# Start-up of the conditioning stage: affine-weight load moved to the other DMA queue, and the first scaled activation chunk split between two engines

A Trainium2 kernel in raw Bass, reviewed for correctness before it was run.

## The reference

~~~python
import numpy as np
import jax
import jax.numpy as jnp
def _softmax(x, axis=-1):
    return jax.nn.softmax(x, axis=axis)
def _gelu(x):
    return jax.nn.gelu(x, approximate=True)
def _silu(x):
    return jax.nn.silu(x)
def _sigmoid(x):
    return jax.nn.sigmoid(x)
def _layernorm(x, axis=-1, eps=1e-05):
    m = jnp.mean(x, axis=axis, keepdims=True)
    v = jnp.var(x, axis=axis, keepdims=True)
    return (x - m) / jnp.sqrt(v + eps)
def _scatter_add(tgt, idx, src, axis=0):
    return tgt.at[idx].add(src)
def _segment_sum(src, seg, n):
    return jax.ops.segment_sum(src, seg, n)
kernel_name = 'mk_adaln_ffn_d1_seqx_r2_54912a'
def setup_inputs(seed: int=0):
    np.random.seed(seed)
    _w = jnp.asarray
    def _rec_inputs():
        import jax
        import jax.numpy as jnp
        _rk = jax.random.key(seed)
        x = -7.109e-05 + 0.9999 * jax.random.normal(jax.random.fold_in(_rk, 1), (8, 512, 512), jnp.float32)
        _lenS = 512 - jax.random.randint(jax.random.fold_in(_rk, 7), (8,), 0, max(1, 512 // 4) + 1, jnp.int32)
        _lenS2 = 512 - jax.random.randint(jax.random.fold_in(_rk, 8), (8,), 0, max(1, 512 // 4) + 1, jnp.int32)
        cond_512 = 0.0061147 + 1.02565 * jax.random.normal(jax.random.fold_in(_rk, 11), (8, 256), jnp.float32)
        return (x, cond_512)
    x, cond_512 = _rec_inputs()
    def _L0_cond_setup():
        import jax, jax.numpy as jnp
        import numpy as np
        W_DIM = 256
        CLAMP = 256.0
        key = jax.random.key(seed)
        ks = jax.random.split(key, 6)
        B, L, C = (8, 4096, 512)
        return {'x': jax.random.normal(ks[0], (B, L, C), dtype=jnp.float32), 'w': jax.random.normal(ks[1], (B, W_DIM), dtype=jnp.float32), 'weight': jax.random.normal(ks[2], (C, C), dtype=jnp.float32), 'bias': jax.random.normal(ks[3], (C,), dtype=jnp.float32), 'affine_w': jax.random.normal(ks[4], (C, W_DIM), dtype=jnp.float32), 'affine_b': jnp.ones((C,), dtype=jnp.float32)}
    _L0_cond_all = _L0_cond_setup()
    _L0_cond_in = {k: v for k, v in _L0_cond_all.items() if k in ('weight', 'bias', 'affine_w', 'affine_b')}
    del _L0_cond_all
    def _L0_ffn_setup():
        import jax, jax.numpy as jnp
        import numpy as np
        from math import ceil
        CAPACITY_FACTOR = 2.0
        MIN_CAPACITY = 4
        key = jax.random.key(seed)
        ks = jax.random.split(key, 4)
        B, S, D, Di, E = (4, 1024, 512, 2048, 8)
        x = jax.random.normal(ks[0], (B, S, D), dtype=jnp.float32)
        Wr = jax.random.normal(ks[1], (D, E), dtype=jnp.float32) * D ** (-0.5)
        W1 = jax.random.normal(ks[2], (E, D, Di), dtype=jnp.float32) * D ** (-0.5)
        b1 = jnp.zeros((E, Di), dtype=jnp.float32)
        W2 = jax.random.normal(ks[3], (E, Di, D), dtype=jnp.float32) * Di ** (-0.5)
        b2 = jnp.zeros((E, D), dtype=jnp.float32)
        return {'x': x, 'Wr': Wr, 'W1': W1, 'b1': b1, 'W2': W2, 'b2': b2}
    _L0_ffn_all = _L0_ffn_setup()
    _L0_ffn_in = {k: v for k, v in _L0_ffn_all.items() if k in ('Wr', 'W1', 'b1', 'W2', 'b2')}
    del _L0_ffn_all
    return {'x': x, 'cond_512': cond_512, 'L0_cond_weight': _L0_cond_in['weight'], 'L0_cond_bias': _L0_cond_in['bias'], 'L0_cond_affine_w': _L0_cond_in['affine_w'], 'L0_cond_affine_b': _L0_cond_in['affine_b'], 'L0_ffn_Wr': _L0_ffn_in['Wr'], 'L0_ffn_W1': _L0_ffn_in['W1'], 'L0_ffn_b1': _L0_ffn_in['b1'], 'L0_ffn_W2': _L0_ffn_in['W2'], 'L0_ffn_b2': _L0_ffn_in['b2']}
def reference(x, cond_512, L0_cond_weight, L0_cond_bias, L0_cond_affine_w, L0_cond_affine_b, L0_ffn_Wr, L0_ffn_W1, L0_ffn_b1, L0_ffn_W2, L0_ffn_b2):
    import jax
    import jax.numpy as jnp
    def _L0_cond_ref(x, w, weight, bias, affine_w, affine_b):
        import jax, jax.numpy as jnp
        import numpy as np
        W_DIM = 256
        CLAMP = 256.0
        B, L, C = x.shape
        gain = 1.0 / np.sqrt(W_DIM).astype(np.float32)
        styles = w @ (affine_w * gain).T + affine_b
        ws = weight[None, :, :] * styles[:, None, :]
        dcoefs = jax.lax.rsqrt(jnp.sum(ws * ws, axis=2) + 1e-08)
        xm = x * styles[:, None, :]
        y = jnp.einsum('blc,oc->blo', xm, weight)
        y = y * dcoefs[:, None, :]
        y = jnp.clip(y + bias, -CLAMP, CLAMP)
        return y
    def _L0_ffn_ref(x, Wr, W1, b1, W2, b2):
        import jax, jax.numpy as jnp
        import numpy as np
        from math import ceil
        CAPACITY_FACTOR = 2.0
        MIN_CAPACITY = 4
        B, S, D = x.shape
        E = Wr.shape[1]
        N = B * S
        k = max(MIN_CAPACITY, ceil(N * CAPACITY_FACTOR / E))
        xt = x.reshape(N, D)
        scores = jax.nn.softmax(xt @ Wr, axis=-1)
        G, idx = jax.lax.top_k(scores.T, k)
        X_in = xt[idx]
        h = jax.nn.gelu(jnp.einsum('ekd,edh->ekh', X_in, W1) + b1[:, None, :], approximate=False)
        X_e = jnp.einsum('ekh,ehd->ekd', h, W2) + b2[:, None, :]
        contrib = (G[..., None] * X_e).reshape(E * k, D)
        out = jnp.zeros((N, D), dtype=x.dtype).at[idx.reshape(-1)].add(contrib)
        return out.reshape(B, S, D)
    x = x + _L0_ffn_ref(_L0_cond_ref(x, cond_512, L0_cond_weight, L0_cond_bias, L0_cond_affine_w, L0_cond_affine_b), L0_ffn_Wr, L0_ffn_W1, L0_ffn_b1, L0_ffn_W2, L0_ffn_b2)
    return x
_drawn_inputs = setup_inputs
def setup_inputs(seed=0):
    import zlib
    import numpy as np
    out = dict(_drawn_inputs(seed))
    spreads = {'L0_cond_affine_b': (1.0, 0.2), 'L0_ffn_b1': (0.0, 0.272), 'L0_ffn_b2': (0.0, 0.1)}
    factors = {}
    for name, (base, spread) in spreads.items():
        noise = np.random.default_rng([zlib.crc32(name.encode()), seed]).standard_normal(out[name].shape)
        drawn = base * np.exp(spread * noise) if base else spread * noise
        out[name] = jnp.asarray(drawn.astype(out[name].dtype))
    for name, factor in factors.items():
        out[name] = (out[name] * factor).astype(out[name].dtype)
    return out
~~~

## The kernel before

This version passed the check below.

Parts that the change does not touch are left out, as marked.

~~~python
import concourse.bass as bass
from concourse import mybir
from contextlib import ExitStack
def adaln_moe_kernel(nc, x0T, xT, x, condT, WT, biasT, affWT, WrT, W1, b1T, W2, b2, out):
    f32 = mybir.dt.float32
    f32r = mybir.dt.float32r
    bf16 = mybir.dt.bfloat16
    i32 = mybir.dt.int32
    u32 = mybir.dt.uint32
    u16 = mybir.dt.uint16
    ALU = mybir.AluOpType
    ACT = mybir.ActivationFunctionType
    AX = mybir.AxisListType
    NB = 8
    NT = 32
    E = 8
    K = 1024
    NJ = 16
    NBLK = 2 * NJ
    NX = E - 1
    CLAMP = 256.0
    y_d = nc.dram_tensor("y_rows", (NT * 128, 1024), u16, kind="Internal").ap()
    s0_d = nc.dram_tensor("scores0", (NT * 128, 1), f32, kind="Internal").ap()
    tab_d = [nc.dram_tensor(f"slots{e}", (K, 2), i32, kind="Internal").ap() for e in range(2, E)]
    ctx = ExitStack()
    with ctx:
        def sb(name, shape, dt):
            return ctx.enter_context(nc.sbuf_tensor(name, shape, dt))
        def sem(name):
            return ctx.enter_context(nc.semaphore(name))
        KB = 1024
# ... lines 32 to 35 left out
        XT = at("XT", 0, [128, 7, 2, 2, 512], f32r)
        RG = at("RG", 56, [128, 2, 3584], f32r)
        RAW = at("RAW", 84, [128, 3, 4, 256], f32)
        ST = at("ST", 96, [128, 4, 256], f32)
        PU = at("PU", 100, [128, 4, 512], f32)
        H = at("H", 108, [128, 16, 1024], f32)
        XR = at("XR", 108, [128, 4, 1024], u16)
        XU = at("XU", 116, [128, 4, 8, 128], u16)
        XF = at("XF", 124, [128, 2, 512], f32)
# ... lines 45 to 47 left out
        WK = at("WK", 0, [128, 14, 2, 512], f32r)
        HK = at("HK", 108, [128, 16, 2, 512], f32r)
# ... lines 50 to 55 left out
        HS = at("HS", 148, [128, 3, 2, 512], f32r)
        HF = at("HF", 160, [128, 2, 512], f32)
        OB = at("OB", 164, [128, 4, 512], f32)
        BG0 = at("BG0", 132, [128, 4, 512], f32)
        XC = at("XC", 0, [128, 2, 2, 4, 512], f32r)
        YH = at("YH", 32, [128, 4, 512], f32r)
        YL = at("YL", 40, [128, 4, 512], f32r)
        WSQ = at("WSQ", 48, [128, 4, 512], f32)
        WHL = at("WHL", 56, [128, 2, 4, 512], f32r)
        RWZ = at("RWZ", 72, [128, 4, 240], f32r)
        YT = [at("YT0", 128, [128, 4, 512], f32), at("YT1", 136, [128, 4, 512], f32)]
# ... lines 67 to 70 left out
        TM = at("TM", 150.5, [128, 64, 4], bf16)
        thr1 = at("thr1", 151, [128, 1], i32)
        Sh = at("Sh", 151.25, [128, 28], bf16)
        GE = at("GE", 144, [128, 63, 28], bf16)
        GE4 = at("GE4", 151.5, [128, 4, 63], bf16)
        AWT = at("AWT", 152, [128, 2, 512], f32)[:, :, :]
        XB = [at(f"XB{i}", 156 + 8 * i, [128, 4, 512], f32)[:, :, :] for i in range(2)]
        B2 = sb("B2", [128, 2, 512], f32)
        RH = sb("RH", [128, 5, NT, 8], bf16)
        HM = sb("HM", [128, NT, 8], bf16)
        S = sb("S", [128, NT, E], f32)
        S2 = sb("S2", [128, 256], f32)
        slot = sb("slot", [128, NT, E], u32)
        VS = sb("VS", [128, NT, E, 2], i32)
        IG = sb("IG", [128, E - 2, 8, 2], u32)
        ident = sb("ident", [128, 128], f32)
        io128 = sb("io128", [128, 128], f32)
        BO = sb("BO", [128, 128], bf16)
        TRI = sb("TRI", [128, 128], bf16)
        b1 = sb("b1", [128, E * NJ], f32)
        idx = sb("idx", [128, 2, 8], u32)
        G = sb("G", [128, 2, 8], f32)
# ... lines 93 to 98 left out
        IR = sb("IR", [128, 128], f32r)
        RW = sb("RW", [128, 4, 2 * E], f32r)
        L1 = sb("L1", [128, 512], f32)
        PS = sb("PS", [128, 4 * E], f32)
        BOS = sb("BOS", [128, 128], bf16)
        KCB = sb("KCB", [128, 3], bf16)
# ... lines 105 to 107 left out
        affb = cin[:, 2 * NB:2 * NB + 4]
        sty = sb("sty", [128, 4, NB], f32)
        dco = sb("dco", [128, 4, NB], f32)
        pidx = sb("pidx", [128, 1], f32)
# ... lines 112 to 117 left out
        SC = OB[:, :, :].rearrange("p c n -> p (c n)")
# ... lines 119 to 124 left out
        XW = XF[:, :, :].rearrange("p a n -> p (a n)")
# ... lines 126 to 147 left out
        TT = early([11, 8], i32)
        C0 = early([8], i32)
        CN = early([8, 8], i32)
# ... lines 151 to 157 left out
        ON = early([128], bf16)
        OS = early([128], bf16)
        DT = early([128], bf16)
# ... lines 161 to 166 left out
        OHT = OH0[:, :, :, :].rearrange("p q k n -> p q (k n)").rearrange("p q (n k) -> p q n k", k=8)
        V = sb("V", [128, 5, 2, NT], bf16)
# ... lines 169 to 171 left out
        PC, PB, PD, PA = 0, 1, 2, 3
        BBt = ctx.enter_context(nc.psum_tensor("BBt", [128, 4, 512], f32))
        Pt = ctx.enter_context(nc.psum_tensor("Pt", [128, 4, 512], f32))
        BB = [BBt[:, i, :] for i in range(4)]
        TB, IB = Pt[:, 0, :], Pt[:, 1, :]
        AB = [Pt[:, 2, :], Pt[:, 3, :]]
# ... lines 178 to 181 left out
        YP = [WSQ[:, :, :].rearrange("p c n -> p (c n)").bitcast(u16).rearrange("p (t k n) -> p t k n", t=4, k=8),
# ... lines 183 to 201 left out
        PROD = {1: (1, 1), 2: (2, 2), 3: (6, 0), 4: (0, 6), 5: (3, 4), 6: (4, 5), 7: (5, 3)}
# ... lines 203 to 208 left out
        XFB = XF[:, :, :].rearrange("p a (b n) -> p (a b) n", b=2)
# ... lines 210 to 225 left out
        OL = PU[:, 0, :]
        def raw_released(eng, u):
# ... lines 228 to 230 left out
            else:
                eng.wait_ge(s_v2l, 16 * n + 2 * (k - 8) + 2)
        s_c = {n: sem(f"s_c_{n}") for n in ("aff", "aff2", "cond", "small", "bias", "b1")}
        s_one = sem("s_one")
        s_wt = [sem(f"s_wt{c}") for c in range(4)]
        s_x0 = [sem(f"s_x0{c}") for c in range(4)]
        s_x = [sem(f"s_x{i}") for i in range(2)]
        s_id = sem("s_id")
# ... lines 239 to 286 left out
        s_V = sem("s_V")
        s_v = sem("s_v")
        s_p = sem("s_p")
        s_R = sem("s_R")
# ... lines 291 to 323 left out
        s_P = {i: sem(f"s_P{i}") for i in range(1, 8)}
        s_cp1 = sem("s_cp1")
        s_u2 = sem("s_u2")
        s_u3 = sem("s_u3")
        s_cc = sem("s_cc")
        s_c12 = sem("s_c12")
        s_gdb = sem("s_gdb")
        s_gca = sem("s_gca")
        s_v2h = sem("s_v2h")
        s_v2l = sem("s_v2l")
        s_hh = sem("s_hh")
        s_hlo = sem("s_hlo")
        s_Bc = sem("s_Bc")
        s_th = sem("s_th")
        s_tl = sem("s_tl")
        s_yt = sem("s_yt")
        s_xhr = sem("s_xhr")
        s_xht = sem("s_xht")
        s_xlr = sem("s_xlr")
        s_xlt = sem("s_xlt")
        s_T = sem("s_T")
        s_gat = [sem(f"s_gat{i}") for i in range(4)]
        s_xh = sem("s_xh")
        s_tr = sem("s_tr")
        s_rdy = sem("s_rdy")
        s_xl = sem("s_xl")
        s_b2 = [sem(f"s_b2{i}") for i in range(2)]
        block = ctx.enter_context(nc.Block(no_gpsimd_drain=True))
        @block.sync
        def _(eng):
            eng.dma_start(AWT[:, :, 0:128], affWT[:, :, 0:128]).then_inc(s_c["aff"], 16)
            for c in range(4):
                eng.dma_start(WTraw[:, c, :], WT[c]).then_inc(s_wt[c], 16)
                eng.dma_start(XB[0][:, c, :], x0T[c]).then_inc(s_x0[c], 16)
                if c == 0:
                    eng.dma_start(AWT[:, :, 128:512], affWT[:, :, 128:512]).then_inc(s_c["aff2"], 16)
            eng.dma_start(XB[1], xT[1]).then_inc(s_x[1], 16)
            eng.dma_start(biasc[:, :], biasT).then_inc(s_c["bias"], 16)
            eng.dma_start(wr[:, :, :], WrT).then_inc(s_c["small"], 16)
            eng.dma_start(b1[:, :], b1T).then_inc(s_c["b1"], 16)
            def load_w1(i):
                if i >= 3:
                    eng.wait_ge(s_w1l, i - 2)
                eng.dma_start(W1R[:, i % 3, :], W1[0, i % NJ]).then_inc(s_raw1[i % 3], 16)
            def load_w2(i):
                if i >= 3:
                    eng.wait_ge(s_w2l, i - 2)
                eng.dma_start(W2R[:, i % 3, :], W2[0, i % NJ]).then_inc(s_raw2[i % 3], 16)
            def load_raw(u):
                e, k = 1 + u // 16, u % 16
                if u >= 3:
                    raw_released(eng, u - 3)
                else:
                    eng.wait_ge(s_w1l, NBLK)
                    eng.wait_ge(s_w2l, NBLK - 2 + u)
                dst = RAW[:, u % 3, :, :].rearrange("p b n -> p (b n)")
                if k < 8:
                    eng.dma_start(dst[:, 0:512], W1[e, 2 * k + 1]).then_inc(s_raw[u % 3], 16)
                    eng.dma_start(dst[:, 512:1024], W1[e, 2 * k]).then_inc(s_raw[u % 3], 16)
                else:
                    eng.dma_start(dst[:, 0:512], W2[e, 2 * k - 16]).then_inc(s_raw[u % 3], 16)
# ... lines 385 to 405 left out
            for b in range(2, NB):
                eng.wait_ge(s_xmh, 4 * (b - 1))
                eng.wait_ge(s_xml, 4 * (b - 1))
                eng.dma_start(XB[b % 2], xT[b]).then_inc(s_x[b % 2], 16)
                if b >= 3:
                    y_rows(b - 3)
# ... lines 412 to 460 left out
        def _(eng):
# ... lines 462 to 499 left out
            eng.iota(T64[:, :], pattern=[[1, 64]], base=0, channel_multiplier=0).then_inc(s_gp64, 1)
            for g, n in ((0, slice(0, 16)), (1, slice(16, 28))):
                eng.wait_ge(s_S, g + 1)
                eng.tensor_copy(Sh[:, n].bitcast(u16), S[:, n, 0:1].bitcast(u16)[:, :, 1]).then_inc(s_gp64, 1)
# ... lines 504 to 597 left out
        def _(eng):
            def xm_hi(b, cs):
# ... lines 600 to 602 left out
                for c in cs:
                    eng.activation(XC[:, b % 2, 0, c, :], XB[b % 2][:, c, :], ACT.Copy,
                                   scale=sty[:, c, b:b + 1]).then_inc(s_xmh, 1)
            def evac(b, o):
                eng.wait_ge(s_cp, 4 * b + o + 1)
                if b >= 2:
                    eng.wait_ge(s_yl, 4 * (b - 1))
                eng.activation(YT[b % 2][:, o, :], BB[o][:, :], ACT.Identity,
                               scale=dco[:, o, b:b + 1], bias=biasc[:, o:o + 1]).then_inc(s_ce, 1)
            def y_hi(b, c):
                if b and c == 0:
                    eng.wait_ge(s_rp, b)
                eng.wait_ge(s_cl, 4 * b + c + 1)
                eng.activation(YH[:, c, :], YT[b % 2][:, c, :], ACT.Copy).then_inc(s_yh, 1)
            def upper(b, c):
                if b >= 2 and c == 0:
                    for t in range(4):
                        eng.wait_ge(s_rt[t], 16 * (b - 1))
                eng.wait_ge(s_cl, 4 * b + c + 1)
                eng.activation(planes(b, 0, c), words(b, c)[:, :, :, 1], ACT.Copy).then_inc(s_pu, 1)
            def l1(g):
                eng.wait_ge(s_rp, (4, 7)[g])
                if g:
                    eng.wait_ge(s_lt, 1)
                eng.activation(L1[:, :], (TB, IB)[g], ACT.Copy).then_inc(s_l1, 1)
            def exps(g):
                n = (16, 12, 4)[g]
                eng.wait_ge(s_lg, g + 1)
                eng.activation(ex[:, 0:n, :], lg[:, 0:n, :], ACT.Exp).then_inc(s_ex, 1)
            eng.dma_start(cin[:, :], condT).then_inc(s_c["cond"], 16)
            for c in range(4):
                eng.wait_ge(s_wt[c], 16)
                eng.activation(wt(0, c), WTraw[:, c, :], ACT.Copy).then_inc(s_wth, 1)
                eng.wait_ge(s_sty, c + 1)
                eng.wait_ge(s_x0[c], 16)
                eng.activation(XC[:, 0, 0, c, :], XB[0][:, c, :], ACT.Copy,
                               scale=sty[:, c, 0:1]).then_inc(s_xmh, 1)
                eng.activation(WSQ[:, c, :], WTraw[:, c, :], ACT.Square).then_inc(s_wsq, 1)
            xm_hi(1, (0, 1, 2, 3))
            eng.wait_ge(s_c["small"], 16)
            eng.activation(RW[:, :, 0:E], wr[:, :, :], ACT.Copy).then_inc(s_wr, 1)
            eng.wait_ge(s_id, 1)
            eng.activation(IR[:, :], ident[:, :], ACT.Copy).then_inc(s_idr, 1)
            eng.wait_ge(s_dvv, 1)
            eng.activation(dsq[:, :, :], dv[:, :, :], ACT.Sqrt).then_inc(s_dsq, 1)
            eng.wait_ge(s_wr, 2)
            eng.wait_ge(s_rz, 1)
            eng.activation(RWZ[:, :, 112:112 + 2 * E], asf(RW[:, :, :]), ACT.Copy).then_inc(s_wr, 1)
            eng.wait_ge(s_dco, 1)
            eng.wait_ge(s_c["bias"], 16)
            for b in range(NB):
                evac(b, 0)
                if b:
                    upper(b - 1, 2)
                    upper(b - 1, 3)
                evac(b, 1)
                if b in (4, 7):
                    l1(b // 5)
                if 0 < b < NB - 1:
                    xm_hi(b + 1, (0, 1))
                evac(b, 2)
                if b == 0:
                    evac(b, 3)
                for c in range(3):
                    y_hi(b, c)
                if 0 < b < NB - 1:
# ... lines 669 to 679 left out
            for c in range(4):
                eng.activation(planes(NB - 1, 1, c), words(NB - 1, c)[:, :, :, 0], ACT.Copy).then_inc(s_pl, 1)
            def w1_hi(i):
                eng.wait_ge(s_raw1[i % 3], 16 * (i // 3 + 1))
                if i >= 3:
                    eng.wait_ge(s_A, i - 2)
                eng.activation(W1S[:, i % 3, 0, :], W1R[:, i % 3, :], ACT.Copy).then_inc(s_w1h, 1)
            def w2_hi(i):
                eng.wait_ge(s_raw2[i % 3], 16 * (i // 3 + 1))
                if i >= 3:
                    eng.wait_ge(s_B, i - 2)
                elif i < 3:
                    eng.wait_ge(s_cp, 4 * NB)
                eng.activation(W2S[:, i % 3, 0, :], W2R[:, i % 3, :], ACT.Copy).then_inc(s_w2h, 1)
            def row_upper(r):
                eng.wait_ge(s_gat[r], 16)
                eng.activation(row_halves(r)[:, :, 1], XR[:, r, 0:512], ACT.Copy).then_inc(s_it, 1)
            def turned_hi(t):
                eng.wait_ge(s_tr, t + 1)
                eng.activation(XT0[0][:, 0, :, 128 * t:128 * t + 128], turned(t), ACT.Copy).then_inc(s_xh, 1)
            def x_upper(r):
                eng.wait_ge(s_xt[r % 4], 16 * (r // 4))
# ... lines 702 to 710 left out
                eng.activation(halves(r)[:, :, 1], XU[:, r % 4, 0:4, :].rearrange("p c n -> p (c n)"),
                               ACT.Copy).then_inc(s_it, 1)
            def x_hi(n):
                eng.wait_ge(s_it, n + 1)
                eng.wait_ge(s_il, n + 1)
                t = n % 4
                eng.activation(XT0[n // 4][:, 0, :, 128 * t:128 * t + 128],
                               XF[:, n % 2, :].rearrange("p (c n) -> p c n", c=4), ACT.Copy).then_inc(s_xh, 1)
            def xp_hi(M):
                n, q = M // 4, slice(128 * (M % 4), 128 * (M % 4) + 128)
                eng.wait_ge(s_il, 10 + 2 * M)
                eng.wait_ge(s_it, 10 + 2 * M)
# ... lines 723 to 729 left out
                eng.activation(XT[:, 0:3, 0, :, q], XFB[:, 1:4, :].rearrange("p b (k n) -> p b k n", k=2),
                               ACT.Copy).then_inc(s_xhr, 1)
                eng.wait_ge(s_T, M + 1)
                eng.activation(XT[:, 3:7, 0, :, q], TT4[:, :, :].rearrange("p b (k n) -> p b k n", k=2),
                               ACT.Copy).then_inc(s_xht, 1)
            def hi_raw(g):
                n, u = g // 8, g + 8 * (g // 8)
# ... lines 737 to 745 left out
                else:
                    eng.wait_ge(s_P[2], g - 1)
                eng.activation(wslot(g)[:, 0, 0:3, :], RAW[:, u % 3, 1:4, :], ACT.Copy).then_inc(s_whr, 1)
            def hi_S(g):
                eng.wait_ge(s_sS, g + 1)
                if g % 8 >= 2:
                    eng.wait_ge(s_P[3], g - 1)
                eng.activation(wslot(g)[:, 0, 3:7, :], ST[:, :, :], ACT.Copy).then_inc(s_whs, 1)
            def copy_p1(g):
                eng.wait_ge(s_P[1], g + 1)
                if g:
                    eng.wait_ge(s_u3, g)
                eng.activation(P1C, (Pt, BBt)[g % 2][:, PA, :], ACT.Copy).then_inc(s_cp1, 1)
            def hidden_bias(j):
                return b1[:, NJ + j:NJ + j + 1]
# ... lines 761 to 773 left out
            def chunk_hi(jj):
# ... lines 775 to 783 left out
                eng.activation(wk(jj)[:, 0, :], RAW[:, u % 3, :, :].rearrange("p b n -> p (b n)")
                               [:, 512 * (j % 2):512 * (j % 2) + 512], ACT.Copy).then_inc(s_v2h, 1)
                eng.wait_ge(s_gdb, 8 * n + j // 2 + 1)
                eng.wait_ge(s_gca, 8 * n + j // 2 + 1)
                eng.activation(hslot(j)[:, 0, :], H[:, j, :], ACT.Copy).then_inc(s_hh, 1)
            def tail_hi(j):
                eng.wait_ge(s_hlo, 16 * (NX - 1) + j + 1)
                eng.activation(hk(j)[:, 0, :], H[:, j, 384:512], ACT.Copy).then_inc(s_th, 1)
            def gated_bias(n, t):
                e = n + 1
                if t == 0:
# ... lines 795 to 797 left out
                    else:
                        eng.wait_ge(s_ig, 16 * (e - 1))
                eng.activation(bg(n, t), B2[:, e % 2, :], ACT.Copy, scale=gate(e, t)).then_inc(s_bg, 1)
            eng.wait_ge(s_cst, 5)
            eng.activation(gtab[:, :], gtab[:, :], ACT.Gelu)
            w1_hi(0)
            w1_hi(1)
            eng.wait_ge(s_hm, 1)
            eng.activation(RH0[:, 0], HM0, ACT.Copy, scale=pidx[:, 0:1]).then_inc(s_R, 1)
            row_upper(0)
            row_upper(1)
# ... lines 809 to 814 left out
            for i in range(NBLK):
# ... lines 816 to 822 left out
                if i == 0:
                    eng.wait_ge(s_c["b1"], 16)
                eng.activation(HF[:, i % 2, :], AB[i % 2][:, :], ACT.Gelu, bias=bias)
                eng.activation(HS[:, i % 3, 0, :], AB[i % 2][:, :], ACT.Gelu, bias=bias).then_inc(s_g, 1)
# ... lines 827 to 841 left out
            for t in range(4):
                eng.activation(BG0[:, t, :], B2[:, 0, :], ACT.Copy, scale=G[:, 0, 4 + t:5 + t]).then_inc(s_bg, 1)
            for n in range(NX):
                for k in range(8):
# ... lines 846 to 866 left out
                        tail_hi(j - 1)
                        if j >= 8:
                            gated_bias(n, j - 8)
                    elif j >= 14:
                        eng.wait_ge(s_hlo, 16 * n + 2 * j - 16)
                        for t in range(4):
                            gated_bias(n, 4 * (j - 14) + t)
                if n + 1 < NX:
                    hi_raw(8 * n + 8)
                    hi_S(8 * n + 8)
                else:
                    tail_hi(15)
        @block.vector
        def _(eng):
            chain = [0]
            def link(ins):
                chain[0] += 1
                ins.then_inc(s_v, 1)
                eng.wait_ge(s_v, chain[0])
            eng.memset(ones[:, :], 1.0).then_inc(s_one, 1)
            eng.wait_ge(s_c["cond"], 16)
            def style(c):
                eng.wait_ge(s_sp, c + 1)
                eng.scalar_tensor_tensor(sty[:, c, :], (TB, IB, *AB)[c][:, 0:8], 1.0 / 16.0,
                                         affb[:, c:c + 1].broadcast_to([128, NB]), ALU.mult, ALU.add).then_inc(s_sty, 1)
            def xm_lo_chunk(b, c):
                eng.wait_ge(s_xmh, 4 * b + c + 1)
                eng.scalar_tensor_tensor(XC[:, b % 2, 1, c, :], XB[b % 2][:, c, :], sty[:, c, b:b + 1],
                                         asf(XC[:, b % 2, 0, c, :]), ALU.mult, ALU.subtract).then_inc(s_xml, 1)
            style(0)
            for c in range(4):
                eng.wait_ge(s_wth, c + 1)
                eng.tensor_tensor(wt(1, c), WTraw[:, c, :], asf(wt(0, c)), ALU.subtract).then_inc(s_wtl, 1)
                if c == 0:
                    style(1)
                xm_lo_chunk(0, c)
                if c == 0:
                    style(2)
                if c == 1:
                    style(3)
                    eng.wait_ge(s_sty, 4)
                    eng.tensor_tensor(sty2[:, :, :], sty[:, :, :], sty[:, :, :], ALU.mult).then_inc(s_sty, 1)
            def xm_lo(b, cs):
                eng.wait_ge(s_x[b % 2], 16 * ((b + 1) // 2))
                for c in cs:
                    xm_lo_chunk(b, c)
            xm_lo(1, (0, 1, 2, 3))
            eng.wait_ge(s_cst, 15)
            link(eng.tensor_scalar(Jm[:, :], Jt[:, :], 7, None, ALU.bitwise_and))
            link(eng.tensor_scalar(BO[:, :], Jm[:, :], 0.0, None, ALU.is_equal))
            link(eng.scalar_tensor_tensor(TRI[:, :], Jt[:, :], 128.0, BO[:, :], ALU.is_gt, ALU.mult))
            link(eng.tensor_scalar(BOS[:, :], BO[:, :], 2.0 ** 64, None, ALU.mult))
            eng.tensor_scalar(ON[:, :], Jt[:, :], 128.0, None, ALU.is_ge)
            eng.tensor_scalar(DT[:, :], Jt[:, :], 128.0, None, ALU.is_lt)
            eng.wait_ge(s_gp64, 1)
            eng.memset(M64[:, :], 0.0)
            eng.memset(TT[:, 10, :], 0)
            link(eng.tensor_scalar(T64[:, :], T64[:, :], 24, None, ALU.logical_shift_left))
            eng.tensor_copy(TM[:, :, :].bitcast(u16), T64[:, :, None].bitcast(u16)[:, :, 1:2].broadcast_to([128, 64, 4]))
            eng.tensor_copy(pidx[:, :], V[:, 0, 0, 0:1])
            eng.memset(sw0[:, :, :], 0.0)
# ... lines 928 to 936 left out
            link(eng.reciprocal(dr[:, :, :], dsq[:, :, :]))
            link(eng.scalar_tensor_tensor(de[:, :, :], dv[:, :, :], -0.5, dr[:, :, :], ALU.mult, ALU.mult))
            link(eng.tensor_tensor(de[:, :, :], de[:, :, :], dr[:, :, :], ALU.mult))
            eng.scalar_tensor_tensor(dco[:, :, :], de[:, :, :], 1.5, dr[:, :, :], ALU.add,
                                     ALU.mult).then_inc(s_dco, 1)
            def clip(b, o):
                eng.wait_ge(s_ce, 4 * b + o + 1)
# ... lines 944 to 956 left out
            def at_least(g, done):
                n = slice(0, 16) if g == 0 else slice(16, NT - 4)
                w = (4, 3)[g]
                eng.wait_ge(s_gp64, g + 2)
# ... lines 961 to 963 left out
            def counted():
                eng.wait_ge(s_v, chain[0])
                with nc.allow_low_precision(reason="counts up to 32 are exact"):
                    eng.tensor_reduce(cnt64[:, 0, 0:63], GE[:, :, 0:16], AX.X, ALU.add).then_inc(s_c64, 1)
            def softmax(g):
# ... lines 969 to 981 left out
                eng.tensor_tensor(S[:, 16 * g:16 * g + n, :], ex[:, 0:n, :],
                                  rs[:, 0:n, None].broadcast_to([128, n, E]), ALU.mult).then_inc(s_S, 1)
            for b in range(NB):
                clip(b, 0)
# ... lines 986 to 1008 left out
                if b == 5:
                    at_least(0, s_v)
                    chain[0] += 1
                    counted()
# ... lines 1013 to 1021 left out
            link(eng.reciprocal(rs[:, 0:4], sm[:, 0:4]))
            last = eng.tensor_tensor(S0[:, NT - 4:NT], ex[:, 0:4, 0], rs[:, 0:4], ALU.mult)
            link(last)
            eng.tensor_tensor(GE4[:, :, :], S0[:, NT - 4:NT, None].broadcast_to([128, 4, 63]),
                              T64f[:, None, 1:64].broadcast_to([128, 4, 63]), ALU.is_ge).then_inc(s_cnt0, 1)
            eng.tensor_tensor(S[:, NT - 4:NT, :], ex[:, 0:4, :],
                              rs[:, 0:4, None].broadcast_to([128, 4, E]), ALU.mult).then_inc(s_S, 1)
            eng.tensor_copy(S0[:, 0:NT - 4], S[:, 0:NT - 4, 0])
            C0f, CNf = C0[:, :].bitcast(f32), CN[:, :, :].bitcast(f32)
# ... lines 1031 to 1034 left out
            for r in range(1, 9):
# ... lines 1036 to 1040 left out
                eng.tensor_tensor(CN[:, :, :], C0[:, :, None].broadcast_to([128, 8, 8]),
                                  TT[:, m + 1:m + 2, :].broadcast_to([128, 8, 8]), ALU.bitwise_or).then_inc(s_v, 1)
                chain[0] += 1
                eng.wait_ge(s_pc0, r + 1)
                eng.wait_ge(s_v, chain[0])
                link(eng.tensor_tensor(CNf[:, 1:8, :], (IB, AB[0])[r % 2][:, 0:7, None].broadcast_to([128, 7, 8]),
                                       CNf[:, 1:8, :], ALU.min))
# ... lines 1048 to 1051 left out
            link(eng.tensor_tensor_scan(sc0[:, :], AB[1][:, 0:2 * NT], sw0.rearrange("p k t -> p (k t)"), 0.0,
                                        ALU.add, ALU.add))
            link(eng.tensor_tensor(sw0[:, :, :], sc0.rearrange("p (k t) -> p k t", k=2), mge[:, :, :], ALU.mult))
            link(eng.scalar_tensor_tensor(sl0[:, :], sw0[:, 0, :], -1.0, sw0[:, 1, :], ALU.add, ALU.add))
            eng.tensor_scalar(slo0[:, :], sl0[:, :], 127, None, ALU.bitwise_and)
# ... lines 1057 to 1066 left out
            def count(n):
# ... lines 1068 to 1074 left out
                for k in range(4):
                    last = eng.tensor_scalar(cnext[:, :, k], cand[:, :], k * (step >> 2), None, ALU.bitwise_or)
                last.then_inc(s_v, 1)
                chain[0] += 1
            def select(n):
                eng.wait_ge(s_pc, n + 1)
                eng.wait_ge(s_v, chain[0])
                link(eng.tensor_tensor(cnextf[:, 1:4, :], (IB, TB)[n % 2][:, 0:3, None].broadcast_to([128, 3, 4]),
                                       cnextf[:, 1:4, :], ALU.min))
                link(eng.tensor_reduce(candf, cnextf.rearrange("p i j -> p j i"), AX.X, ALU.max))
            thr = candf[:, 0:1]
            def ranks():
                for h in range(2):
                    q = slice(128 * h, 128 * h + 128)
                    eng.tensor_scalar(mg[:, q], S2[:, q], thr, None, ALU.is_gt, ALU.add, accum_out=r1[:, h:h + 1])
                    last = eng.tensor_scalar(me[:, q], S2[:, q], thr, None, ALU.is_equal, ALU.add,
# ... lines 1091 to 1093 left out
                for h in range(2):
                    q = slice(128 * h, 128 * h + 128)
                    eng.tensor_tensor_scan(sg[:, q], mg[:, q], mg[:, q], 0.0, ALU.add, ALU.max)
                    last = eng.tensor_tensor_scan(se[:, q], me[:, q], me[:, q], 0.0, ALU.add, ALU.max)
                link(last)
            def offsets():
                eng.wait_ge(s_off, 1)
                for h in range(2):
                    q = slice(128 * h, 128 * h + 128)
                    eng.scalar_tensor_tensor(sa[:, q], sg[:, q], IB[:, h:h + 1], mg[:, q], ALU.add, ALU.mult)
                    eng.scalar_tensor_tensor(sbq[:, q], se[:, q], IB[:, 2 + h:3 + h], me[:, q],
                                             ALU.add, ALU.mult).then_inc(s_slot, 1)
            def slots():
                eng.wait_ge(s_slt, 1)
# ... lines 1108 to 1126 left out
            def build_rhs(e):
# ... lines 1128 to 1138 left out
                if e:
                    eng.tensor_tensor(RH[:, :, :, :], V[:, :, 1, :, None].broadcast_to([128, 5, NT, 8]),
                                      HM[:, None, :, :].broadcast_to([128, 5, NT, 8]), ALU.mult).then_inc(s_R, 1)
                else:
                    eng.tensor_tensor(RH0[:, 1], V[:, 1, 0:1, :].broadcast_to([128, 8, NT]), HM0,
                                      ALU.mult).then_inc(s_R, 1)
            def build_oh(e, q):
                if e:
# ... lines 1147 to 1210 left out
            def xp_lo(M):
                q = slice(128 * (M % 4), 128 * (M % 4) + 128)
                eng.wait_ge(s_xhr, M + 1)
                eng.tensor_tensor(XT[:, 0:3, 1, :, q], XFB[:, 1:4, :].rearrange("p b (k n) -> p b k n", k=2),
# ... lines 1215 to 1219 left out
            def sums(g):
# ... lines 1221 to 1228 left out
                first = chain[0]
                eng.tensor_tensor(ST[:, 0, :], r[:, 0, :], r[:, 1, :], ALU.add).then_inc(s_v, 1)
                eng.tensor_tensor(ST[:, 2, :], r[:, 0, :], r[:, 2, :], ALU.subtract)
                eng.wait_ge(s_v, first)
                link(eng.tensor_tensor(ST[:, 1, :], ST[:, 0, :], r[:, 2, :], ALU.subtract))
                eng.tensor_tensor(ST[:, 3, :], r[:, 3, :], ST[:, 1, :], ALU.subtract).then_inc(s_sS, 1)
# ... lines 1235 to 1276 left out
            def evac(n, t):
# ... lines 1278 to 1284 left out
                eng.scalar_tensor_tensor(ob(n, t), (Pt, BBt)[t // 4][:, t % 4, :], gate(e, t),
                                         add, ALU.mult, ALU.add).then_inc(s_ob, 1)
            def evac_add():
                eng.wait_ge(s_b2[0], 16)
# ... lines 1289 to 1294 left out
            def evac_mul(t):
                eng.wait_ge(s_g0, 16 * 8)
                eng.wait_ge(s_ev, t + 1)
                eng.tensor_scalar(OB[:, t, :], OB[:, t, :], G[:, 0, t:t + 1], None, ALU.mult).then_inc(s_ob, 1)
            def evac_second(t):
                if t == 0:
# ... lines 1301 to 1306 left out
                eng.scalar_tensor_tensor(OB[:, t, :], BB[t][:, :], G[:, 0, 4 + t:5 + t], BG0[:, t, :],
                                         ALU.mult, ALU.add).then_inc(s_ob, 1)
            w1_lo(0)
            w1_lo(1)
# ... lines 1311 to 1405 left out
        def _(eng):
# ... lines 1407 to 1412 left out
            def style(c):
                for k in range(2):
                    last = mm((TB, IB, *AB)[c][:, 0:8], AWT[:, k, 128 * c:128 * c + 128], cT[:, k, :],
                              start=(k == 0), stop=(k == 1))
                    if c == 0 and k == 0:
                        busy(1)
                last.then_inc(s_sp, 1)
            def demod(o, c):
                if o == 0:
                    eng.wait_ge(s_wsq, c + 1)
                    if c == 0:
                        eng.wait_ge(s_sty, 5)
                mm((TB, IB, *AB)[o][:, 64:64 + NB], WSQ[:, c, 128 * o:128 * o + 128], sty2[:, c, :],
                   start=(c == 0), stop=(c == 3)).then_inc(s_dp, 1)
            def cond(b, o, cs):
                if b and cs[0] == 0:
                    eng.wait_ge(s_ce, 4 * (b - 1) + o + 1)
                for c in cs:
                    if o == 0:
                        eng.wait_ge(s_xmh, 4 * b + c + 1)
                        eng.wait_ge(s_xml, 4 * b + c + 1)
                    for n, (a, d) in enumerate(((0, 0), (0, 1), (1, 0))):
                        last = mm(BB[o][:, :], wt(a, c)[:, 128 * o:128 * o + 128], XC[:, b % 2, d, c, :],
                                  start=(c == 0 and n == 0), stop=(c == 3 and n == 2))
                if cs[-1] == 3:
                    last.then_inc(s_cp, 1)
            def cond0(c):
                order = [(o, a, d) for a, d in ((0, 0), (1, 0), (0, 1)) for o in range(4)]
                if c == 3:
                    order = [(o, a, d) for o in range(4) for a, d in ((0, 0), (1, 0), (0, 1))]
                eng.wait_ge(s_xmh, c + 1)
                for n, (o, a, d) in enumerate(order):
                    if c == 0 and n in (4, 8):
                        eng.wait_ge(s_c["aff2"], 16)
                        style(n // 4)
                    if c == 1 and n == 0:
                        style(3)
                    if a == 1:
                        eng.wait_ge(s_wtl, c + 1)
                    if d == 1:
                        eng.wait_ge(s_xml, c + 1)
                    last = mm(BB[o][:, :], wt(a, c)[:, 128 * o:128 * o + 128], XC[:, 0, d, c, :],
                              start=(c == 0 and a == 0 and d == 0), stop=(c == 3 and d == 1))
                    if c == 3 and d == 1:
                        last.then_inc(s_cp, 1)
                    if c == 2:
                        demod(n % 4, n // 4)
                if c == 2:
                    for o in range(4):
                        demod(o, 3)
            def router(b):
                if b == 0:
                    eng.wait_ge(s_wr, 3)
                    eng.wait_ge(s_dvv, 1)
                lo = 112 - 32 * (b % 4)
                for c in range(4):
                    eng.wait_ge(s_yh, 4 * b + c + 1)
                    eng.wait_ge(s_yl, 4 * b + c + 1)
                    for n, Y in enumerate((YH, YL)):
                        last = mm((TB, IB)[b // 4], RWZ[:, c, lo:lo + 128], Y[:, c, :],
                                  start=(b % 4 == 0 and c == 0 and n == 0), stop=(b in (3, 6) and c == 3 and n == 1))
                last.then_inc(s_rp, 1)
# ... lines 1475 to 1487 left out
            def router_t(g):
# ... lines 1489 to 1494 left out
                last.then_inc(s_lt, 1)
            eng.wait_ge(s_c["aff"], 16)
            eng.wait_ge(s_c["cond"], 16)
            style(0)
            busy(3)
# ... lines 1500 to 1601 left out
            def A_pair(i, t):
                eng.wait_ge(s_xh, t + 2)
                eng.wait_ge(s_w1h, i + 1)
                eng.wait_ge(s_w1l, i + 1)
                q = slice(128 * t, 128 * t + 256)
                order = [(c, a, 0) for c in range(4) for a in range(2)] + [(c, 0, 1) for c in range(4)]
                for n, (c, a, d) in enumerate(order):
# ... lines 1609 to 1770 left out
_OUT = (8, 512, 512)
def kernel(x, cond_512, L0_cond_weight, L0_cond_bias, L0_cond_affine_w, L0_cond_affine_b, L0_ffn_Wr,
# ... lines 1773 to 1800 left out
    args = {n: nc.dram_tensor(f"in_{n}", a.shape, f32, kind="ExternalInput").ap() for n, a in arrays.items()}
    out = nc.dram_tensor("out_0", (4096, 512), f32, kind="ExternalOutput").ap()
# ... lines 1803 to 1806 left out
~~~

## The change

The change shortens the path to the first conditioning matmul. The first 128 columns of the affine weights are now loaded from the ScalarE queue beside the conditioning input, so the sync queue starts at once on the weight and activation chunks. The scaling of chunk 0 of batch 0 is split: ScalarE produces columns 0 to 255 of the high part and VectorE produces columns 256 to 511 with a per-partition multiply by the same style column. TensorE then waits for both halves before `cond0(0)`.

~~~diff
--- before.py
+++ after.py
@@ -350,9 +350,8 @@
         s_b2 = [sem(f"s_b2{i}") for i in range(2)]
         block = ctx.enter_context(nc.Block(no_gpsimd_drain=True))
         @block.sync
         def _(eng):
-            eng.dma_start(AWT[:, :, 0:128], affWT[:, :, 0:128]).then_inc(s_c["aff"], 16)
             for c in range(4):
                 eng.dma_start(WTraw[:, c, :], WT[c]).then_inc(s_wt[c], 16)
                 eng.dma_start(XB[0][:, c, :], x0T[c]).then_inc(s_x0[c], 16)
                 if c == 0:
@@ -629,14 +628,16 @@
                 n = (16, 12, 4)[g]
                 eng.wait_ge(s_lg, g + 1)
                 eng.activation(ex[:, 0:n, :], lg[:, 0:n, :], ACT.Exp).then_inc(s_ex, 1)
             eng.dma_start(cin[:, :], condT).then_inc(s_c["cond"], 16)
+            eng.dma_start(AWT[:, :, 0:128], affWT[:, :, 0:128]).then_inc(s_c["aff"], 16)
             for c in range(4):
                 eng.wait_ge(s_wt[c], 16)
                 eng.activation(wt(0, c), WTraw[:, c, :], ACT.Copy).then_inc(s_wth, 1)
                 eng.wait_ge(s_sty, c + 1)
                 eng.wait_ge(s_x0[c], 16)
-                eng.activation(XC[:, 0, 0, c, :], XB[0][:, c, :], ACT.Copy,
+                n = slice(0, 512 if c else 256)
+                eng.activation(XC[:, 0, 0, c, n], XB[0][:, c, n], ACT.Copy,
                                scale=sty[:, c, 0:1]).then_inc(s_xmh, 1)
                 eng.activation(WSQ[:, c, :], WTraw[:, c, :], ACT.Square).then_inc(s_wsq, 1)
             xm_hi(1, (0, 1, 2, 3))
             eng.wait_ge(s_c["small"], 16)
@@ -893,8 +894,10 @@
                 eng.wait_ge(s_xmh, 4 * b + c + 1)
                 eng.scalar_tensor_tensor(XC[:, b % 2, 1, c, :], XB[b % 2][:, c, :], sty[:, c, b:b + 1],
                                          asf(XC[:, b % 2, 0, c, :]), ALU.mult, ALU.subtract).then_inc(s_xml, 1)
             style(0)
+            eng.wait_ge(s_x0[0], 16)
+            link(eng.tensor_scalar(XC[:, 0, 0, 0, 256:512], XB[0][:, 0, 256:512], sty[:, 0, 0:1], None, ALU.mult))
             for c in range(4):
                 eng.wait_ge(s_wth, c + 1)
                 eng.tensor_tensor(wt(1, c), WTraw[:, c, :], asf(wt(0, c)), ALU.subtract).then_inc(s_wtl, 1)
                 if c == 0:
@@ -1440,8 +1443,10 @@
                 order = [(o, a, d) for a, d in ((0, 0), (1, 0), (0, 1)) for o in range(4)]
                 if c == 3:
                     order = [(o, a, d) for o in range(4) for a, d in ((0, 0), (1, 0), (0, 1))]
                 eng.wait_ge(s_xmh, c + 1)
+                if c == 0:
+                    eng.wait_ge(s_v, 1)
                 for n, (o, a, d) in enumerate(order):
                     if c == 0 and n in (4, 8):
                         eng.wait_ge(s_c["aff2"], 16)
                         style(n // 4)
~~~

## The check

The check is the build for the chip, then a run in the instruction-level simulator with its race detector on. The run must end, and the outputs must be finite and agree with the reference within bounds. The ways it can end:

A. it passes
B. a data race: two accesses to the same memory (SBUF, PSUM or DRAM) that nothing orders, a PSUM bank conflict among them
C. a semaphore race: a wait that different increments can meet, or an increment or clear that is not ordered with a wait and can change what the wait sees
D. deadlock or hang: instructions wait on each other for ever, whether the build finds the cycle, the simulator stops, or the run times out
E. NaN or inf turns up in an output or on the way
F. wrong values: finite, but they differ from the reference by more than the check allows
G. a read of memory that was never written or still holds another tile's data, or an access out of bounds
H. the build refuses the kernel: no space, an operand or instruction that the hardware rules do not allow, or a check of the builder such as low-precision accumulation
I. the chip stops the program with an error

## The review, before the run

**`sty[:, 0, 0:1]`, the place of least trust.** `style(0)` on VectorE writes `sty[:, 0, :]` with a `scalar_tensor_tensor` that increments `s_sty` to 1. The next VectorE compute instruction is the new `tensor_scalar(XC[:, 0, 0, 0, 256:512], ..., sty[:, 0, 0:1], None, ALU.mult)`, which reads that column as its pointer scalar.

The only wait between them is `eng.wait_ge(s_x0[0], 16)`. That semaphore counts a DMA issued by sync with no dependence on `style(0)`, so its completion says nothing about the style write. `link` wraps the new instruction, so its increment and wait come after the read. They protect the result and not the input.

Program order on VectorE is not enough. The Trainium skill's VectorE page says the drain between ops does not make a same-engine read-after-write safe. Its measured case is a `[P,1]` value used as the next op's per-partition scalar, read stale in every trial.

The rest of the kernel obeys this rule:
- Before `sty2`, VectorE waits on its own `s_sty` with `eng.wait_ge(s_sty, 4)`.
- ScalarE waits `s_sty >= c + 1` before it uses `sty` as a scale.
- `xm_lo_chunk` waits `s_xmh`, which ScalarE raises only after its own `s_sty` wait, so it is ordered transitively.
- Dependent VectorE chains use `link`.

The new read has none of these. An `eng.wait_ge(s_sty, 1)` before it would close the gap. A race detector that follows semaphores has no edge between the write and this read.

**XC chunk 0.** ScalarE writes columns 0:256 and VectorE writes 256:512, which are disjoint. TensorE waits `s_xmh >= 1` and `s_v >= 1`, covering both halves. `xm_lo_chunk(0, 0)` reads all 512 columns after `s_xmh >= 1` and after `link`'s wait on `s_v`, so both halves are ordered for it. The later overwrite for batch 2 follows TensorE's use of batch 0, presumably through a wait in the unshown lines of `xm_hi`. Safe.

**XB[0].** The new read waits `s_x0[0] >= 16`. The reload for b=2 waits `s_xmh >= 4` and `s_xml >= 4`. The `s_xml` increments come from VectorE after `link` has confirmed the new instruction, so the read precedes the reload. Safe.

**`s_v` counts.** The new `link` is the first use: `chain[0]` becomes 1, `s_v` becomes 1, and later links shift together because they use `chain[0]`. TensorE's literal 1 matches. Only VectorE instructions are seen to increment it. A literal wait on `s_v` in an unshown line would now be off by one, but none is visible.

**AWT load.** The same slice raises the same semaphore once, to 16, and TensorE waits for `s_c["aff"]`. The `aff2` load covers columns 128:512, which do not overlap. ScalarE can issue plain DMAs, as it already does for `cin`. Safe.

**Deadlock.** `style(0)` on TensorE needs only the two loads and the `memset` of `ones` that opens VectorE's block. VectorE then needs `s_x0[0]`, and ScalarE needs `s_wt[0]`, `s_sty >= 1` and `s_x0[0]`. TensorE's `cond0(0)` needs those two results and issues `style(1)` after four matmuls, which VectorE reaches after its first `wtl`. No cycle.

**Build rules and numerics.** A `tensor_scalar` with a pointer scalar and a `None` second operand already appears in `evac_mul`, and VectorE already writes f32r tiles. The low part subtracts the stored high part, so any small rounding difference between engines is absorbed. The local name `n` in the ScalarE block is rebound by its later loops and is harmless.

**Wrong values or unwritten reads.** A stale read would find `sty` still unwritten. The race detector should report the unordered pair first.

Chances: A 8%, B 85%, C 1%, D 1%, E 1%, F 1%, G 1%, H 2%, I 0%.

Forecast: B.

## The result

The version failed with a data race.

~~~text
RaceCondition: Single-core race (core 0)
READ(sty) without proper synchronization with prior op WRITE(sty) which is DVE instruction #2, but this READ is only synchronized with DVE instructions through #1.
Prior Instruction I-4836 : DVE TensorScalarPtr wait:S[s_sp]>=1 out=[dt.float32@sty_set:[[32, 128], [1, 8]]] in=[dt.float32@Pt_set:[[2048, 128], [1, 8]], 0.0625, dt.float32@cin_set+16:[[20, 128], [0, 8]]] op0=AluOpType.mult reverse0=False op1=AluOpType.add reverse1=False apply_transpose=False is_tensor_scalar_addr=False is_scalar_tensor_tensor=True is_tensor_tensor_scan=False negate_second_output=False  update:S[s_sty]++1
Current Instruction I-4838 : DVE TensorScalarPtr wait:S[s_x00]>=16 out=[dt.float32r@XC_74_set+256:[[8192, 128], [1, 256]]] in=[dt.float32@XB0_92_set+256:[[2048, 128], [1, 256]], dt.float32@sty_set:[[32, 128], [1, 1]]] op0=AluOpType.mult reverse0=False op1=AluOpType.bypass reverse1=False apply_transpose=False is_tensor_scalar_addr=False is_scalar_tensor_tensor=False is_tensor_tensor_scan=False negate_second_output=False  update:S[s_v]++1
~~~

## The repair

A later version passed the same check. Against the failing version:

~~~diff
--- before.py
+++ after.py
@@ -890,18 +890,19 @@
                 eng.wait_ge(s_sp, c + 1)
                 eng.scalar_tensor_tensor(sty[:, c, :], (TB, IB, *AB)[c][:, 0:8], 1.0 / 16.0,
                                          affb[:, c:c + 1].broadcast_to([128, NB]), ALU.mult, ALU.add).then_inc(s_sty, 1)
             def xm_lo_chunk(b, c):
                 eng.wait_ge(s_xmh, 4 * b + c + 1)
                 eng.scalar_tensor_tensor(XC[:, b % 2, 1, c, :], XB[b % 2][:, c, :], sty[:, c, b:b + 1],
                                          asf(XC[:, b % 2, 0, c, :]), ALU.mult, ALU.subtract).then_inc(s_xml, 1)
             style(0)
             eng.wait_ge(s_x0[0], 16)
+            eng.wait_ge(s_sty, 1)
             link(eng.tensor_scalar(XC[:, 0, 0, 0, 256:512], XB[0][:, 0, 256:512], sty[:, 0, 0:1], None, ALU.mult))
             for c in range(4):
                 eng.wait_ge(s_wth, c + 1)
                 eng.tensor_tensor(wt(1, c), WTraw[:, c, :], asf(wt(0, c)), ALU.subtract).then_inc(s_wtl, 1)
                 if c == 0:
                     style(1)
                 xm_lo_chunk(0, c)
                 if c == 0:
                     style(2)
~~~

## Why

**The fault.** The change adds two lines right after `style(0)` in the VectorE block:

`eng.wait_ge(s_x0[0], 16)`
`link(eng.tensor_scalar(XC[:, 0, 0, 0, 256:512], XB[0][:, 0, 256:512], sty[:, 0, 0:1], None, ALU.mult))`

`style(0)` writes `sty[:, 0, :]` and signals completion through `.then_inc(s_sty, 1)`. The new `tensor_scalar` reads `sty[:, 0, 0:1]` as its per-partition scalar, and nothing before it waits on `s_sty`.

**How the message comes about.** The first VectorE instruction is `eng.memset(ones[:, :], 1.0)`. The second is the `scalar_tensor_tensor` of `style(0)`. The tool prints that one as I-4836: it waits on `s_sp`, writes `sty_set` and updates `s_sty`. This is the "DVE instruction #2" of the message.

The reader, I-4838, waits only on `S[s_x00]>=16` and takes `sty_set` with pattern `[[32, 128], [1, 1]]` as input. `s_x0[0]` counts a load issued by sync, which waits for nothing that VectorE does. No semaphore edge leads from #2 to the read, so the tool calls the read synchronized "only ... through #1". How #1 came to be covered is not shown. A path from `s_one` through TensorE to `s_sp` would fit.

The `link` around the new instruction does not help. Its increment of `s_v` and the wait for it come after the `tensor_scalar`. They order the result for later readers, such as `xm_lo_chunk(0, 0)` and the wait that `cond0` makes on `s_v`. They do not order its input.

**Why the version before was clean.** After `style(0)` the next VectorE instruction was `wt(1, c)`, which does not touch `sty`. The first VectorE read of `sty` was in `xm_lo_chunk(0, 0)`, behind `eng.wait_ge(s_xmh, 4 * b + c + 1)`. ScalarE raises `s_xmh` only after its own `eng.wait_ge(s_sty, c + 1)`. The write therefore reached VectorE's read by way of ScalarE. The change put a read of `sty` ahead of that detour.

**The repair.** It is one added line, `eng.wait_ge(s_sty, 1)`, between the wait on the load and the `tensor_scalar`. When VectorE reaches it, `style(0)` is the only instruction issued so far that increments `s_sty`. `style(1)` to `style(3)` and the `sty2` product come later in the same in-order program. A value of 1 can therefore only mean that `style(0)` has completed.

The wait adds no cycle of its own, because the increment belongs to an instruction that precedes it on the same engine. This is a cure and not a way to quiet the checker, since the read now waits for the write to complete.

**What had no part in it.** The repair touches nothing else, and the later version passed. The moved `affWT` load, the 256-column split of `XC`, the shift of the `s_v` count by one and the `s_v` wait in `cond0` therefore stand as they were.

**What stays open.** The failing run stopped at the race, so the values it would have produced are not known.

## On a chip

A chip can be harmed too: the Trainium skill's VectorE page reports that a `[P,1]` result used as the next VectorE op's per-partition scalar, with no semaphore between, was read stale in every trial, though the writer measured there was a `tensor_reduce`. Here the wait on `s_x0[0]` may or may not hide the race, depending on when that load lands. By the code, a stale but finite style would be partly made up by the low part, which subtracts the stored high part, while a NaN or inf in the old bytes would carry through (not run).

## The review in hindsight

The review was right in letter, place and cause, and its proposed `eng.wait_ge(s_sty, 1)` is the line of the repair. The deciding step was to list what stood between the write of `sty` and its new reader. It then asked of that one wait, "That semaphore counts a DMA issued by sync with no dependence on `style(0)`", whether it said anything about the write.

It also saw that `link` signals after the read: "They protect the result and not the input." Comparing the new read with the existing readers of `sty`, each ordered by `s_sty` or through `s_xmh`, confirmed that the gap was new. Its clearing of the disjoint `XC` halves, the `s_v` count, the moved load and the absence of a cycle agrees with the later pass, where all of these were unchanged. No real flaw shows in its account of the race.

## What to carry to other kernels

When work moves from one engine to another, list every input of the moved instruction and find a semaphore wait that covers each producer (for a producer on the same engine, a wait or an explicit drain), even a producer that is the instruction just before on the same engine. Program order does not stand in for that wait: the race detector rejected it here, and the Trainium skill's VectorE page reports stale scalar reads on trn2. A completion helper wrapped around an instruction signals after it, so it does not order the instruction behind the writers of its inputs. An older reader may have been safe through a third engine, and a read placed earlier loses that path.
